# A change to a kernel

A Trainium2 kernel in raw Bass. Each change is traced through the code before it is run; then its result is given, and at the end why.

## The inputs

The reference program's inputs, by name, type and shape:

~~~text
L0_attn_a_u: float32 [1, 2048, 256]
L0_attn_a_W_in: float32 [1288, 256]
L0_attn_a_conv_w: float32 [768, 4]
L0_attn_a_conv_b: float32 [768]
L0_attn_a_dt_bias: float32 [8]
L0_attn_a_A_log: float32 [8]
L0_attn_a_Dp: float32 [8]
L0_attn_a_norm_w: float32 [512]
L0_attn_a_W_out: float32 [256, 512]
L0_attn_b_norm1_w: float32 [256]
L0_attn_b_left_W: float32 [256, 256]
L0_attn_b_left_b: float32 [256]
L0_attn_b_right_W: float32 [256, 256]
L0_attn_b_right_b: float32 [256]
L0_attn_b_conv_w: float32 [4, 256]
L0_attn_b_conv_b: float32 [256]
L0_attn_b_ga_W: float32 [256, 256]
L0_attn_b_ga_b: float32 [256]
L0_attn_b_gx_W: float32 [256, 256]
L0_attn_b_gx_b: float32 [256]
L0_attn_b_a_param: float32 [256]
L0_attn_b_out_W: float32 [256, 256]
L0_attn_b_out_b: float32 [256]
L0_attn_b_norm2_w: float32 [256]
L0_attn_b_up1_W: float32 [256, 768]
L0_attn_b_up1_b: float32 [768]
L0_attn_b_up2_W: float32 [256, 768]
L0_attn_b_up2_b: float32 [768]
L0_attn_b_down_W: float32 [768, 256]
L0_attn_b_down_b: float32 [256]
L0_ffn_router_w: float32 [256, 8]
L0_ffn_gate_w: float32 [8, 256, 512]
L0_ffn_up_w: float32 [8, 256, 512]
L0_ffn_down_w: float32 [8, 512, 256]
~~~

## The kernel

This version passes the check below. Parts that the changes do not touch are left out, as marked.

~~~python
from contextlib import ExitStack
import numpy as np
import concourse.bass as bass
from concourse import mybir
F32 = mybir.dt.float32
I32 = mybir.dt.int32
U32 = mybir.dt.uint32
ALU = mybir.AluOpType
ACT = mybir.ActivationFunctionType
AX = mybir.AxisListType
P = 128
TOKENS, D = 2048, 256
KD = D // P
NT = TOKENS // P
NS = NT // 2
ST = 2 * P
# ... lines 17 to 23 left out
E, FI = 8, 512
# ... lines 25 to 28 left out
ROOM = NT
MEAN, RSTD, PROB, ID = D, D + 1, D + 2, D + 3
ROW = D + 4
# ... lines 32 to 37 left out
def wait_apart(e, passed, sem, value):
    e.wait_ge(sem, value)
    e.sem_inc(passed, 1)
class Memory:
# ... lines 42 to 47 left out
    def sem(self, name):
        return self.ctx.enter_context(self.nc.semaphore(name))
class Phase(Memory):
    def __init__(self, nc, ctx):
        super().__init__(nc, ctx)
        self.sems, self.loop_sems, self.reserved = [], [], {}
    def sem(self, name):
        self.sems.append(super().sem(name))
        return self.sems[-1]
    def loop_sem(self, name):
        if name in self.reserved:
            return self.reserved.pop(name)
        self.loop_sems.append(self.sem(name))
# ... lines 61 to 73 left out
    def clear(self, e):
        for s in self.sems:
            e.sem_clear(s)
def make_constants(m, zeros, zeros_made, cum):
# ... lines 78 to 91 left out
    ready, filled = m.sem("const_ready"), m.sem("const_filled")
# ... lines 93 to 125 left out
def router_stage(m, c, w, x, r, slots_in, tag, bank, x_wait, pe_wait_x, pe_wait_rank,
# ... lines 127 to 143 left out
    passed_v, passed_g, scattered = m.sem(tag + "passed_v"), m.sem(tag + "passed_g"), r["scattered"][tag]
# ... lines 145 to 258 left out
    def pool_scatter(g, s, q=0):
# ... lines 260 to 263 left out
        for t in range(2):
            g.indirect_dma_start(slots_in[:, :], bass.IndirectOffsetOnAxis(pos_i[:, t:t + 1], 0),
# ... lines 266 to 276 left out
def group_stage(m, c, r, R, tag, bank, pe_wait_bank):
# ... lines 278 to 293 left out
    counts_ps, group_step = m.sem(tag + "counts_ps"), m.sem(tag + "group_step")
# ... lines 295 to 331 left out
def mamba_phase(nc, a, c, w, x, r, slots_in, x_loaded, load_router, load_expert_part, fill_slots, later_loop_sems):
    ident, tri_le, tri_gt, ones = c["ident"], c["tri_le"], c["tri_gt"], c["ones"]
    with ExitStack() as ctx:
        m = Phase(nc, ctx)
        sb, sem = m.sb, m.sem
# ... lines 337 to 371 left out
        win_loaded = [sem(f"win_loaded{k}") for k in range(3)]
        win_ps, win_done = sem("win_ps"), sem("win_done")
        wout_loaded, wout_ps, wout_done = sem("wout_loaded"), sem("wout_ps"), sem("wout_done")
        par_loaded, par_done, waits_passed = sem("par_loaded"), sem("par_done"), sem("waits_passed")
        part_done, soft_loaded, soft_step, soft_exp = (sem(n) for n in "part_done soft_loaded soft_step soft_exp".split())
        cs_out, csb_in = sem("cs_out"), [sem(f"csb_in{q}") for q in range(2)]
# ... lines 378 to 393 left out
        R = router_stage(
            m, c, w, x, r, slots_in, "ra_", b[0], rows_of=lambda s: xn[s % 2], rows_free=rows_free, direct=True, rank_bank=b[6],
# ... lines 396 to 398 left out
        pe_group, dve_group = group_stage(m, c, r, R, "ra_", b[1],
# ... lines 400 to 779 left out
        def dve_conv(v, s, g, taps=(2, 1, 0)):
            bank = xbc_bank(s, g)[:, :].rearrange("p (j t) -> p j t", j=2)
            for tap in taps:
# ... lines 783 to 1072 left out
            load_router(sp)
            sp.dma_start(r["a_param"][:, :], a["a_param"].rearrange("(k p) -> p k", p=P), allow_slow_non_contiguous=True).then_inc(
                soft_loaded, 16)
        def scalar_loads(act):
            load_x(act, 0)
            act.dma_start(conv_w[:, :, :], a["conv_w"].rearrange("(r p) w -> p r w", p=P)).then_inc(par_loaded, 16)
            for dst, src in ((conv_b, "conv_b"), (norm_w, "norm_w")):
                act.dma_start(dst[:, :], a[src].rearrange("(r p) -> p r", p=P), allow_slow_non_contiguous=True).then_inc(par_loaded, 16)
            for dst, src in ((dt_bias, "dt_bias"), (neg_a, "A_log"), (d_skip, "Dp")):
                act.dma_start(dst[:, :], a[src].partition_broadcast(P)).then_inc(par_loaded, 16)
            for t in range(1, 4):
                load_x(act, t)
        m.start_loop_sems((sync_loads, scalar_loads), later_loop_sems)
        with nc.Block() as block:
            @block.sync
            def _(sp):
                for k in range(3):
                    sp.wait_ge(win_loaded[k], 16 * (1 + (k == 2)))
                sp.wait_ge(wout_loaded, 16)
                for t in range(4):
                    sp.wait_ge(x_loaded[t], 16)
                sp.wait_ge(par_loaded, 16 * 6)
                load_expert_part(sp, 1)
                sp_cs_out(sp, 0)
                sp_csb(sp, 0)
                sp_csb(sp, 1)
                fill_slots(sp, 0)
                sp_csb(sp, 2)
                sp_csb(sp, 3)
                load_expert_part(sp, 2)
                sp_cs_out(sp, 1)
                sp_csb(sp, 4)
                sp_csb(sp, 5)
                load_expert_part(sp, 3)
                for g in range(6, NT):
                    sp_csb(sp, g)
                    if g - 5 < NS:
                        fill_slots(sp, g - 5)
                sp.wait_ge(L_done, after(NT))
                load_expert_part(sp, 4)
            @block.tensor
            def _(pe):
                pe.wait_ge(c["ready"], 3)
                pe_setup(pe)
                pe.wait_ge(w["loaded"][0], 16)
                pe_before(pe)
                for s in range(NS):
                    pe_slot(pe, s, 0)
                    pe_slot(pe, s, 1)
                pe_end(pe)
            @block.scalar
            def _(act):
                act_setup(act)
                act_before(act)
                for s in range(NS):
                    act_slot_0(act, s)
                    act_slot_1(act, s)
                act_end(act)
            @block.vector
            def _(v):
                v.wait_ge(c["ready"], 3)
                dve_stats(v, 0, 4)
                dve_setup(v)
                dve_before(v)
                for s in range(NS):
                    dve_slot_0(v, s)
                    dve_slot_1(v, s)
                dve_end(v)
            @block.gpsimd
            def _(g_):
                c["fill"](g_)
                pool_before(g_)
                for s in range(NS):
                    pool_slot(g_, s, 0)
                    pool_slot(g_, s, 1)
                pool_end(g_)
    return m
class MoeSems:
    def __init__(self, m, tag):
        self.loop_sems = [m.sem(tag + n) for n in (
# ... lines 1153 to 1159 stand in the diff
        sb = m.sb
        b = m.banks(tag + "b")
        table, rows, small_i = r["table"], r["rows"], r["small_i"]
        xin, xres, xs = sb(tag + "xin", [P, ROW]), sb(tag + "xres", [P, ROW]), sb(tag + "xs", [P, D])
        xT = sb(tag + "xT", [P, KD, P])
        sg, h, yout = (sb(tag + n, [P, s]) for n, s in (("sg", FI), ("h", FI), ("y", D)))
        hT, token = sb(tag + "hT", [P, KF, P]), sb(tag + "token", [P, 1], U32)
        rows_now = [sb(f"{tag}rows_now{q}", [P, 1], U32) for q in range(2)]
        waits_passed, waits_passed_g = sems.waits_passed, sems.waits_passed_g
        xin_loaded, xres_loaded, y_stored = sems.xin_loaded, sems.xres_loaded, sems.y_stored
        (picked, picked_again, xs_done, xT_ps, xT_done, gu_ps, sg_done, h_done, hT_ps, hT_done, y_ps,
         y_done) = sems.loop_sems
        def load_count(e):
            return e.value_load(small_i[0:1, 0:1], min_val=NT, max_val=NT + E - 1)
        def tiles(e, up, down, fixed=2):
            up(e, 0)
            for s in range(1, fixed):
                up(e, s, lambda: down(e, s - 1))
            count = load_count(e)
            with e.Fori(fixed, count) as s:
                up(e, s, lambda: down(e, s - 1))
            down(e, e.value_load(small_i[0:1, 2:3], min_val=NT - 1, max_val=NT + E - 2))
        def expert_of(e, s):
            return e.value_load(table[0:1, bass.ds(s, 1)], min_val=0, max_val=E - 1)
        def pe_x(pe, s):
            pe.wait_ge(xs_done, after(s + 1))
            pe.wait_ge(xT_done, after(s))
            for k in range(KD):
                last = pe.transpose(b[0][:, k * P:(k + 1) * P], xs[:, k * P:(k + 1) * P], ident[:, :])
            last.then_inc(xT_ps, 1)
        def pe_up(pe, s, between=lambda: None):
            ex = expert_of(pe, s)
            pe.wait_ge(xT_done, after(s + 1))
            for bank, name in ((b[1], "gate"), (b[2], "up")):
                for k in range(KD):
                    last = pe.matmul(bank[:, :], xT[:, k, :], w[name][:, bass.ds(ex, 1), k, :].rearrange("p a f -> p (a f)"),
                                     start=(k == 0), stop=(k == KD - 1))
                last.then_inc(gu_ps, 1)
            pe_x(pe, s + 1)
            between()
            pe.wait_ge(h_done, after(s + 1))
            for k in range(KF):
                last = pe.transpose(b[3][:, k * P:(k + 1) * P], h[:, k * P:(k + 1) * P], ident[:, :])
            last.then_inc(hT_ps, 1)
        def pe_down(pe, s):
            ex = expert_of(pe, s)
            pe.wait_ge(hT_done, after(s + 1))
            pe.wait_ge(y_done, after(s * 2))
            for k in range(KF):
                last = pe.matmul(b[4][:, 0:D], hT[:, k, :], w["down"][:, bass.ds(ex, 1), k, :].rearrange("p a f -> p (a f)"),
                                 start=(k == 0), stop=(k == KF - 1))
            last.then_inc(y_ps, 1)
        def act_x(act, s):
            act.wait_ge(xT_ps, after(s + 1))
            act.activation(xT[:, :, :].rearrange("p k t -> p (k t)"), b[0][:, 0:D], ACT.Copy).then_inc(xT_done, 1)
        def act_up(act, s, between=lambda: None):
            act.wait_ge(gu_ps, after(s * 2 + 1))
            act.wait_ge(h_done, after(s))
            act.activation(sg[:, :], b[1][:, :], ACT.Silu).then_inc(sg_done, 1)
            act_x(act, s + 1)
            if isinstance(s, int) and 0 <= s - (NT - len(scales)) < len(scales):
                scales[s - (NT - len(scales))](act)
        def dve_x(v, s):
            v.wait_ge(xin_loaded, s * 16 + 16)
            v.wait_ge(xT_ps, after(s))
            v.tensor_scalar(xs[:, :], xin[:, 0:D], xin[:, MEAN:MEAN + 1], xin[:, RSTD:RSTD + 1], ALU.subtract,
                            ALU.mult).then_inc(xs_done, 1)
            dve_pick(v, s + 1)
        def dve_pick(v, s):
            v.tensor_copy(rows_now[0][:, :], rows[:, bass.ds(s, 1)]).then_inc(picked, 1)
        def dve_pick_again(v, s):
            v.tensor_copy(rows_now[1][:, :], rows[:, bass.ds(s, 1)]).then_inc(picked_again, 1)
        def dve_up(v, s, between=lambda: None):
            dve_x(v, s + 1)
            v.wait_ge(sg_done, after(s + 1))
            v.wait_ge(gu_ps, after(s * 2 + 2))
            v.wait_ge(hT_ps, after(s))
            v.tensor_tensor(h[:, :], sg[:, :], b[2][:, :], ALU.mult).then_inc(h_done, 1)
            between()
            v.wait_ge(hT_ps, after(s + 1))
            v.wait_ge(y_ps, after(s))
            v.tensor_copy(hT[:, :, :].rearrange("p k t -> p (k t)"), b[3][:, :]).then_inc(hT_done, 1)
        def dve_down(v, s):
            v.wait_ge(y_ps, after(s + 1))
            v.wait_ge(xres_loaded, s * 16 + 16)
            if not isinstance(s, int) or s:
                v.wait_ge(y_stored, s * 16)
            v.tensor_copy(token[:, :], xres[:, ID:ID + 1]).then_inc(y_done, 1)
            dve_pick_again(v, s + 1)
            v.scalar_tensor_tensor(out=yout[:, :], in0=b[4][:, 0:D], scalar=xres[:, PROB:PROB + 1], in1=xres[:, 0:D],
                                   op0=ALU.mult, op1=ALU.add).then_inc(y_done, 1)
        def pool_load(g, s):
            g.wait_ge(xs_done, after(s))
            wait_apart(g, waits_passed_g, picked, after(s + 1))
            g.indirect_dma_start(xin[:, :], None, slots_in[:, :], bass.IndirectOffsetOnAxis(rows_now[0][:, 0:1], 0)).then_inc(
                xin_loaded, 16)
        def pool_load_again(g, s):
            g.wait_ge(y_done, after(s * 2))
            wait_apart(g, waits_passed_g, picked_again, after(s + 1))
            g.indirect_dma_start(xres[:, :], None, slots_in[:, :], bass.IndirectOffsetOnAxis(rows_now[1][:, 0:1], 0)).then_inc(
                xres_loaded, 16)
        def pool_store(g, s):
            wait_apart(g, waits_passed_g, y_done, after(s * 2 + 2))
            g.indirect_dma_start(dst, bass.IndirectOffsetOnAxis(token[:, 0:1], 0), yout[:, :], None).then_inc(y_stored, 16)
        def pool_tile(g, s):
            pool_load(g, s + 2)
            if isinstance(s, int) and not s:
                return
            pool_load_again(g, s)
            pool_store(g, s - 1)
        with nc.Block() as block:
            @block.tensor
            def _(pe):
                for s in w["loaded"][1:]:
                    pe.wait_ge(s, 16)
                pe_x(pe, 0)
                tiles(pe, pe_up, pe_down)
            @block.scalar
            def _(act):
                act.activation(sg[:, 0:1], c["eps"][:, 0:1], ACT.Silu)
                act_x(act, 0)
                tiles(act, act_up, lambda *_: None, NT if scales else 2)
            @block.vector
            def _(v):
                dve_pick(v, 0)
                dve_pick_again(v, 0)
                dve_x(v, 0)
                tiles(v, dve_up, dve_down)
            @block.gpsimd
            def _(g):
                g.wait_ge(r["scattered"][rows_from], 32 * NS)
                pool_load(g, 0)
                pool_load_again(g, 0)
                pool_load(g, 1)
                g.memset(r["cum"][:, :, :], 0.0)
                early = max(1, -(-len(prepare) // PIECES))
                assert early <= NT
                for s in range(early):
                    pool_tile(g, s)
                    for piece in prepare[s * PIECES:(s + 1) * PIECES]:
                        piece(g)
                with g.Fori(early, load_count(g)) as s:
                    pool_tile(g, s)
# ... lines 1303 to 1308 stand in the diff
                    then(sp)
                wait_apart(sp, waits_passed, xres_loaded, stores)
                wait_apart(sp, waits_passed, xin_loaded, stores + 32)
def griffin_weights(m, a):
    w, loads = {}, []
    for name, rows, cols in (("left_W", D, D), ("right_W", D, D), ("ga_W", D, D), ("gx_W", D, D), ("out_W", D, D),
                             ("up1_W", D, F), ("up2_W", D, F), ("down_W", F, D)):
        w[name] = m.sb("g_" + name, [P, rows // P, cols])
        loads.append((w[name][:, :, :], a[name].rearrange("(k p) f -> p k f", p=P)))
    for name, n in (("norm1_w", KD), ("left_b", KD), ("right_b", KD), ("g_conv_b", KD), ("ga_b", KD), ("gx_b", KD),
                    ("norm2_w", KD), ("up1_b", KU), ("up2_b", KU)):
        w[name] = m.sb("g_" + name, [P, n])
        loads.append((w[name][:, :], a[name].rearrange("(k p) -> p k", p=P)))
    w["g_conv_w"] = m.sb("g_conv_w", [P, TAPS, KD])
    loads.append((w["g_conv_w"][:, :, :], a["g_conv_w"].rearrange("t (k p) -> p t k", p=P)))
    for name in ("out_b", "down_b"):
        w[name] = m.sb("g_" + name, [P, D])
        loads.append((w[name][:, :], a[name].partition_broadcast(P)))
    w["tap_b"] = m.sb("g_tap_b", [P, KD])
    return w, loads
def prepare_griffin_weights(w, n_loads, loaded, prepared, scaled):
    def taps(g):
        g.wait_ge(loaded, 16 * n_loads)
        g.tensor_tensor(w["tap_b"][:, :], w["g_conv_w"][:, TAPS - 1, :], w["right_b"][:, :], ALU.mult).then_inc(prepared, 1)
        g.wait_ge(prepared, 1)
        g.tensor_tensor(w["tap_b"][:, :], w["tap_b"][:, :], w["g_conv_b"][:, :], ALU.add).then_inc(prepared, 1)
        for name in ("ga_b", "gx_b"):
            g.tensor_scalar(w[name][:, :], w[name][:, :], 0.5, None, ALU.mult).then_inc(prepared, 1)
    def scale(name, norm, k):
        def piece(act):
            act.wait_ge(loaded, 16 * n_loads)
            act.activation(w[name][:, k, :], w[name][:, k, :], ACT.Copy, scale=w[norm][:, k:k + 1]).then_inc(scaled, 1)
        return piece
    return [taps], [scale(name, norm, k) for name, norm in (
        ("left_W", "norm1_w"), ("right_W", "norm1_w"), ("up1_W", "norm2_w"), ("up2_W", "norm2_w")) for k in range(KD)]
GRIFFIN_SEMS = [*("g_" + n for n in GRIFFIN_STEPS), *("rg_" + n for n in ROUTER_STEPS)]
def griffin_phase(nc, m, c, w, experts, x, r, slots_in, load_x1):
    ident = c["ident"]
    with ExitStack() as ctx:
        m.ctx = ctx
        sb, sem, loop_sem = m.sb, m.sem, m.loop_sem
        b = m.banks("gb")
        stats, mv, rstd, veps = (sb("g_" + n, s) for n, s in (
            ("stats", [P, 2, 6]), ("mv", [P, 2, 2]), ("rstd", [P, 2, 1]), ("veps", [P, 2, 1])))
        unit, s1, eps8 = sb("g_unit", [P, 2, 1]), sb("g_s1", [P, 2, 1]), sb("g_eps8", [P, 2])
        xl, xlb = sb("g_xl", [P, 2, D]), [sb(f"g_xlb{q}", [P, 2, D]) for q in range(2)]
        xn, xnT = sb("g_xn", [P, 2, D]), sb("g_xnT", [P, KD, ST])
        left = [sb(f"g_left{q}", [P, KD, ST]) for q in range(2)]
        rpre, xcv = sb("g_rpre", [P, KD, TAPS - 1 + ST]), sb("g_xcv", [P, KD, ST])
        tr, ti, a, tl, a2, u = (sb("g_" + n, [P, KD, ST]) for n in "tr ti a tl a2 u".split())
        carry = sb("g_carry", [P, KD])
        prod = [sb(f"g_prod{q}", [P, KD, ST]) for q in range(2)]
        sp4, sp4n = r["sp4"], r["sp4n"]
        x1, x1n, x1nT = sb("g_x1", [P, 2, D]), sb("g_x1n", [P, 2, D]), sb("g_x1nT", [P, KD, ST])
        ms, mse, s2 = sb("g_ms", [P, 2]), sb("g_mse", [P, 2]), sb("g_s2", [P, 2])
        sq = sb("g_sq", [P, 2, D], mybir.dt.bfloat16)
        gl = [sb(f"g_gl{j}", [P, ST]) for j in range(3)]
        up_banks = (b[4], b[6], b[7])
        mT = sb("g_mT", [P, KU, ST])
        S = {n: loop_sem("g_" + n) for n in GRIFFIN_STEPS}
        R = router_stage(m, c, experts, x, r, slots_in, "rg_", b[5],
                         x_wait=lambda v, s: v.wait_ge(S["x_done"], after(s + 1)),
                         pe_wait_x=lambda pe, s: None,
                         pe_wait_rank=lambda pe, s: None, rank_bank=b[0])
        pe_group, dve_group = group_stage(m, c, r, R, "rg_", b[3],
                                          lambda pe: pe.wait_ge(S["x_done"], after(NS)))
        eps_made, passed_v, passed_g = (sem("g_" + n) for n in "eps_made passed_v passed_g".split())
        xt2 = lambda s: x[:, bass.ds(2 * s, 2), :]
        row2 = lambda ap: ap.unsqueeze(1).to_broadcast([P, 2, D])
        def pe_transposes(pe, bank, src, done):
            for t in range(2):
                for k in range(KD):
                    last = pe.transpose(bank[:, k * ST + t * P:k * ST + (t + 1) * P], src[:, t, k * P:(k + 1) * P], ident[:, :])
            last.then_inc(done, 1)
        def pe_features(pe, bank, weight, rhs):
            for j in range(KD):
                for k in range(KD):
                    last = pe.matmul(bank[:, j * ST:(j + 1) * ST], w[weight][:, k, j * P:(j + 1) * P], rhs[:, k, :],
                                     start=(k == 0), stop=(k == KD - 1))
            return last
# ... lines 1389 to 1480 left out
        def act_A2(act, s, q):
            act.wait_ge(S["tl_done"], after(2 * s))
            act.wait_ge(S["u_done"], after(s))
            for n, (dst, bias) in enumerate(((tr, "ga_b"), (ti, "gx_b"))):
                act.wait_ge(S["gate_ps"], at(s, 2, n + 1))
                for j in range(KD):
                    act.activation(dst[:, j, :], b[1 + n][:, j * ST:(j + 1) * ST], ACT.Tanh, scale=0.5,
                                   bias=w[bias][:, j:j + 1]).then_inc(S["gates_done"], 1)
        def act_A3(act, s, q):
# ... lines 1490 to 1492 left out
            for dst, func, by, done in ((a, ACT.Exp, sp4, "a_done"), (tl, ACT.Tanh, sp4n, "tl_done")):
                for j in range(KD):
                    act.activation(dst[:, j, :], tr[:, j, :], func, scale=by[:, j:j + 1], bias=by[:, j:j + 1]).then_inc(
# ... lines 1496 to 1499 left out
        def act_sq(act, s):
            act.wait_ge(S["x1_done"], after(s + 1))
            act.wait_ge(S["mse_done"], after(s))
            for t in range(2):
                act.activation(sq[:, t, :], x1[:, t, :], ACT.Square, scale=D ** -0.5, accum_out=ms[:, t:t + 1]).then_inc(
# ... lines 1505 to 1602 left out
        def dve_x1(v, s, q):
# ... lines 1604 to 1606 left out
            v.tensor_tensor(x1[:, :, :].rearrange("p t d -> p (t d)"), b[5][:, :], xlb[q][:, :, :].rearrange("p t d -> p (t d)"),
                            ALU.add).then_inc(S["x1_done"], 1)
        def dve_x1n(v, s):
# ... lines 1610 to 1612 left out
            for t in range(2):
                v.tensor_scalar(x1n[:, t, :], x1[:, t, :], s2[:, t:t + 1], None, ALU.mult).then_inc(S["x1n_done"], 1)
# ... lines 1615 to 1684 left out
        def pool_xadd(g, s):
            wait_apart(g, passed_g, S["xdb_done"], after(s + 1))
            g.tensor_tensor(xt2(s), xt2(s), x1[:, :, :], ALU.add).then_inc(S["xadd_done"], 1)
# ... lines 1688 to 1700 left out
            if behind:
                R2(g, s - 1, 1 - q)
                R3(g, s - 1, 1 - q)
                R["pool_scatter"](g, s - 1, 1 - q)
        def pool_end(g):
            R["pool"][3](g, NS - 2, 0)
            for piece in (*R["pool"][:3], R["pool_scatter"]):
                piece(g, NS - 1, 1)
        def program(e, first, body, end):
            for piece, s in first:
                piece(e, s, s)
            body(e, 0, 0, 2, False)
            with e.Fori(0, NS // 2 - 2) as i:
                body(e, 2 * i + 1, 1, 2, True)
                body(e, 2 * i + 2, 0, 2, True)
            for s in range(NS - 3, NS):
                body(e, s, s % 2, min(2, NS - 1 - s), True)
            end(e)
        with nc.Block() as block:
            @block.sync
            def _(sp):
                load_x1(sp, 2, NS)
            @block.tensor
            def _(pe):
                program(pe, ((pe_A0, 0), (pe_right, 0), (pe_left, 0), (pe_A0, 1), (pe_A2, 0), (pe_right, 1)), pe_body, pe_end)
            @block.scalar
            def _(act):
                program(act, ((act_A0, 0), (act_right, 0), (act_left, 0), (act_A0, 1), (act_A2, 0), (act_A3, 0), (act_root, 0),
                              (act_right, 1)), act_body,
                        act_end)
            @block.vector
            def _(v):
                dve_setup(v)
                program(v, (*((piece, s) for s in range(2) for piece in (dve_stats, dve_xl, dve_xn)), (dve_conv, 0), (dve_q, 0),
                            (dve_scan, 0)), dve_body, dve_end)
                v.wait_ge(R["noted"], after(NS))
            @block.gpsimd
            def _(g):
                g.memset(eps8[:, :], 1e-8).then_inc(eps_made, 1)
                g.wait_ge(eps_made, 1)
                program(g, ((pool_norm, 0), (pool_norm, 1), (pool_biases, 0), (pool_biases, 1)), pool_body, pool_end)
_PARTS = {"u": "L0_attn_a_u", "W_in": "L0_attn_a_W_in", "conv_w": "L0_attn_a_conv_w", "conv_b": "L0_attn_a_conv_b",
          "dt_bias": "L0_attn_a_dt_bias", "A_log": "L0_attn_a_A_log", "Dp": "L0_attn_a_Dp",
          "norm_w": "L0_attn_a_norm_w", "W_out": "L0_attn_a_W_out",
          "router": "L0_ffn_router_w", "gate": "L0_ffn_gate_w", "up": "L0_ffn_up_w", "down": "L0_ffn_down_w",
          "g_conv_w": "L0_attn_b_conv_w", "g_conv_b": "L0_attn_b_conv_b"}
_PARTS.update({n: "L0_attn_b_" + n for n in (
    "norm1_w left_W left_b right_W right_b ga_W ga_b gx_W gx_b a_param out_W out_b norm2_w up1_W up1_b up2_W up2_b "
    "down_W down_b").split()})
def build(nc, a, out):
    with ExitStack() as ctx:
        m = Memory(nc, ctx)
        r = {"x": m.sb("x", [P, NT, ROW]), "onehot": m.sb("onehot", [P, NT, E]), "pos": m.sb("pos", [P, NT]),
             "cum": m.sb("cum", [P, 2, E]), "need": m.sb("need", [P, E]), "ends": m.sb("ends", [P, E]),
             "table": m.sb("table", [1, MAXT], I32), "rows": m.sb("rows", [P, MAXT], U32), "small_i": m.sb("small_i", [1, 3], I32),
             "a_param": m.sb("a_param", [P, KD]), "soft": m.sb("soft", [P, 8, KD]), "sp4": m.sb("sp4", [P, KD]),
             "sp4n": m.sb("sp4n", [P, KD]),
             "scattered": {tag: m.sem(tag + "scattered") for tag in ("ra_", "rg_")},
             "x1_in": [m.sem(f"x1_in{s}") for s in range(NS)]}
        x = r["x"][:, :, 0:D]
        x_loaded = [m.sem(f"x_loaded{t}") for t in range(4)]
        zeros, zeros_made, slots_filled = m.sb("zeros", [P, ROW]), m.sem("zeros_made"), m.sem("slots_filled")
        r["slots_filled"] = slots_filled
        c = make_constants(m, zeros, zeros_made, r["cum"])
        c["csd"] = nc.dram_tensor("csd", (NT * NH, P), F32).ap()
        w = {"router": m.sb("router", [P, KD, E]), "gate": m.sb("gate", [P, E, KD, FI]), "up": m.sb("up", [P, E, KD, FI]),
             "down": m.sb("down", [P, E, KF, D]), "loaded": [m.sem(f"experts_loaded{k}") for k in range(5)]}
        slots_in = nc.dram_tensor("slots_in", (E * ROOM * P, ROW), F32).ap()
        x1 = nc.dram_tensor("x1", (TOKENS, D), F32).ap()
        def load_expert_part(sp, k):
            name = (None, "gate", "up", "down", "down")[k]
            e0, e1 = ((0, E), (0, E), (0, E), (0, E - 2), (E - 2, E))[k]
            sp.dma_start(w[name][:, e0:e1, :, :], a[name][e0:e1, :, :].rearrange("e (k p) f -> p e k f", p=P)).then_inc(
                w["loaded"][k], 16)
        def fill_slots(sp, k):
            sp.wait_ge(zeros_made, 1)
            if k:
                sp.wait_ge(slots_filled, 32 * k)
            rooms = slots_in.rearrange("(e t p) d -> p e t d", e=E, p=P)
            for t in range(2):
                sp.dma_start(rooms[:, :, 2 * k + t, :], zeros[:, :].unsqueeze(1).to_broadcast([P, E, ROW])).then_inc(slots_filled, 16)
        def load_router(sp):
            sp.dma_start(w["router"][:, :, :], a["router"].rearrange("(k p) e -> p k e", p=P)).then_inc(w["loaded"][0], 16)
        moe_sems = {tag: MoeSems(m, tag) for tag in ("f1_", "f2_")}
        mamba = mamba_phase(nc, a, c, w, x, r, slots_in, x_loaded, load_router, load_expert_part, fill_slots,
                            [s for sems in moe_sems.values() for s in sems.loop_sems])
        gw, loads = griffin_weights(m, a)
        griffin_loaded = m.sem("griffin_loaded")
        def load_griffin(dst, src):
            def piece(g):
                g.dma_start(dst, src, allow_slow_non_contiguous=True).then_inc(griffin_loaded, 16)
            return piece
        def load_x1(sp, s0, s1):
            for s in range(s0, s1):
                sp.dma_start(x[:, 2 * s:2 * s + 2, :], x1[s * ST:(s + 1) * ST, :].rearrange("(r p) d -> p r d", p=P)).then_inc(
                    r["x1_in"][s], 16)
# ... lines 1797 to 1808 stand in the diff
    import numpy as _np
    import concourse.bacc as _bacc
    from concourse import mybir as _mybir
    from concourse.bass_utils import run_bass_kernel_spmd as _run
    nc = _bacc.Bacc("TRN2", target_bir_lowering=False, num_devices=1)
    arrays, args = {}, {}
    for short, name in _PARTS.items():
        v = _np.ascontiguousarray(inputs[name])
        arrays[f"in_{name}_dram"] = v
        args[short] = nc.dram_tensor(f"in_{name}_dram", v.shape, _mybir.dt.from_np(v.dtype), kind="ExternalInput").ap()
    out = nc.dram_tensor("out_0_dram", (1, TOKENS, D), _mybir.dt.float32, kind="ExternalOutput").ap()
    build(nc, args, out)
    r = _run(nc, [arrays], core_ids=[0])
    return r.results[0]["out_0_dram"]
~~~

## The check

Each version is built for the chip and then run in the instruction-level simulator with its race detector on. The run must end, and the outputs must be finite and agree with the reference within bounds. A version can fail by a data race, a semaphore race, a deadlock, NaN or inf, wrong values, a read of memory that it has not written, or a refusal by the build. The simulator fills memory that was never written with NaN and refuses most reads of bytes that still belong to an earlier tile.

## Change 1, to the kernel above

~~~diff
--- before.py
+++ after.py
@@ -1153,7 +1153,7 @@
             "picked picked_again xs_done xT_ps xT_done gu_ps sg_done h_done hT_ps hT_done y_ps y_done").split()]
         self.xin_loaded, self.xres_loaded, self.y_stored = (m.sem(tag + n) for n in "xin_loaded xres_loaded y_stored".split())
         self.waits_passed, self.waits_passed_g = (m.sem(tag + n) for n in "waits_passed waits_passed_g".split())
-def moe_phase(nc, c, w, slots_in, dst, r, rows_from, tag, sems, prepare=(), scales=(), then=None):
+def moe_phase(nc, c, w, slots_in, dst, r, rows_from, tag, sems, prepare=(), scales=(), aside=None, then=None):
     ident = c["ident"]
     with ExitStack() as ctx:
         m = Phase(nc, ctx)
@@ -1303,6 +1303,8 @@
                 pool_store(g, g.value_load(small_i[0:1, 2:3], min_val=NT - 1, max_val=NT + E - 2))
             @block.sync
             def _(sp):
+                if aside:
+                    aside(sp)
                 stores = sp.value_load(small_i[0:1, 1:2], min_val=16 * NT, max_val=16 * (NT + E - 1))
                 wait_apart(sp, waits_passed, y_stored, stores)
                 if then:
@@ -1797,12 +1799,13 @@
         griffin = Phase(nc, ctx)
         griffin.reserve(GRIFFIN_SEMS)
         def start_griffin(g):
+            mamba.clear(g)
             for s in griffin.loop_sems:
                 g.sem_inc(s, START)
         griffin_prepared = m.sem("griffin_prepared")
         taps, scales = prepare_griffin_weights(gw, len(loads), griffin_loaded, griffin_prepared, m.sem("griffin_scaled"))
-        pieces = [*(load_griffin(dst, src) for dst, src in loads), mamba.clear, start_griffin, *taps]
-        moe_phase(nc, c, w, slots_in, x1[:, :], r, "ra_", "f1_", moe_sems["f1_"], prepare=pieces, scales=scales, then=lambda sp: load_x1(sp, 0, 2))
+        pieces = [*(load_griffin(dst, src) for dst, src in loads), *taps]
+        moe_phase(nc, c, w, slots_in, x1[:, :], r, "ra_", "f1_", moe_sems["f1_"], prepare=pieces, scales=scales, aside=start_griffin, then=lambda sp: load_x1(sp, 0, 2))
         griffin_phase(nc, griffin, c, gw, w, x, r, slots_in, load_x1)
         moe_phase(nc, c, w, slots_in, out[0, :, :], r, "rg_", "f2_", moe_sems["f2_"])
 def kernel(**inputs):
~~~

### Trace

1. The hunks in order.
   - `moe_phase` gains an argument `aside=None`.
   - The sync block calls `aside(sp)` first, ahead of the `value_load` of `stores`.
   - `start_griffin` now begins with `mamba.clear(g)`, then adds START to each of `griffin.loop_sems`. It is passed as `aside` to the first MoE phase. `mamba.clear` and `start_griffin` leave `pieces`, so they move from Pool to SP.
   - No buffer, bank or shape changes.

2. Are the instructions legal on SP? `clear` issues `e.sem_clear(s)`, and `start_griffin` issues `g.sem_inc(s, START)` with `g` bound to `sp`. SP already executes `sem_inc` inside `wait_apart(sp, waits_passed, ...)`. The Trainium skill describes SyncE as the engine for barriers and semaphore operations, so these operations suit it.

3. Does the clear overtake Mamba work that still needs a semaphore? It used to sit on Pool behind several tiles; now it is SP's first work in the block. Mamba's five programs sit in one `nc.Block()`, closed before `moe_phase` opens another. The MoE block already depends on that boundary: `dve_pick(v, 0)` writes `rows_now[0]` with no wait, and ACT writes `sg[:, 0:1]` at once, both in space that Mamba's closed ExitStack may have returned. A boundary that let another engine lag would already corrupt those buffers.

4. Can a late DMA increment a cleared semaphore? SP waits for `win_loaded`, `wout_loaded`, `x_loaded` and `par_loaded` (16 * 6) inside the Mamba block. The scatter increments `r["scattered"][tag]`, made by `Memory`, and `slots_filled` is also a `Memory` semaphore; neither is in `mamba.sems`. The users of `cs_out` and `csb_in` and the wait for `soft_loaded` are left out. Apart from the `a_param` load on `soft_loaded`, whose wait is left out, the printed lines show no DMA left on a Phase semaphore.

5. Does the clear wipe semaphores live in the MoE phase? `MoeSems(m, tag)` is built with the `Memory` object, so the 12 loop semaphores, `xin_loaded`, `xres_loaded`, `y_stored` and the two `waits_passed` are outside `mamba.sems`. They are also created before `mamba_phase`, while none of its semaphores is free, so no number is shared.

6. Can a semaphore created after Mamba's exit have one of its numbers? Candidates that the first MoE block touches are `griffin_loaded`, the reserved Griffin names, `griffin_prepared` and `griffin_scaled`.
   - `griffin_loaded`: the old order issued 20 load DMAs and cleared afterwards on Pool. Sharing would have erased part of 16 * 20 = 320 and hung `g.wait_ge(loaded, 16 * n_loads)`. It is therefore not shared.
   - Griffin loop semaphores: clear precedes START on the same SP queue, and users run in the next block.
   - `griffin_prepared`: Pool increments it and waits for 1 in `taps`. Formerly the clear came earlier on Pool; now nothing orders SP's clear with that wait. If the number is shared, this is a semaphore race. Allocation and `reserve` are left out, so sharing is not shown.
   - `griffin_scaled`: ACT increments it, and no printed line waits on it.

7. What happens to Pool's schedule? Loads number 8 + 9 + 1 + 2 = 20, so `prepare` falls from 23 pieces to 21 with `taps`. `early = max(1, -(-len(prepare) // PIECES))` can only stay or shrink, so `early <= NT` holds. With early at least 1, tile 0 stays static. First trip: `pool_load(g, 2)`, return. Tile 1: load 3, load again 1, store 0. A middle tile 8: load 10, load again 8, store 7. The last store still comes from the `value_load`. `taps` remains after all load pieces, and the 320 it needs is produced by DMAs already issued.

8. Can SP hang or delay others? `aside` contains no wait. Then SP waits for `y_stored`, runs `load_x1(sp, 0, 2)`, and waits for `xres_loaded` at `stores` and for `xin_loaded` at `stores + 32`, as before. No MoE engine waits for the clear or START. The second call leaves `aside` None, and `if aside:` skips it.

9. Does Griffin start with the right counts? SP's clears and increments all precede its closing waits in the MoE block, and Griffin's users start after that block. START is added once per loop semaphore, since the Pool piece is gone.

10. Weighing: the riskiest point is the clear becoming unordered with `griffin_prepared` on Pool, harmful only if that number came from Mamba's set. No printed line establishes that. The phase boundary covers Mamba's own uses, and `mamba.clear(g)` before `g.sem_inc(s, START)` covers Griffin's. The forecast is a pass, with a semaphore race as the main alternative.

Verdict before the run: it passes the check (chance of passing: 69 in 100).

### Result

The version failed with a semaphore race.

~~~text
SemaphoreRace: Pool (I-4832) increments semaphore 197:griffin_prepared from 0 to 1 but is not ordered after SP (I-4946), which cleared it: on hardware the increment may land before that and be discarded.
~~~

## Trying a fix

Step 6 named this hazard. The message confirms the sharing: SP's `mamba.clear(g)` cleared semaphore 197 (I-4946), and Pool's increment of `griffin_prepared` from 0 to 1 (I-4832) is unordered with it. Pool must wait for the clear; ACT's `griffin_scaled` increments have the same gap.

~~~diff
--- before.py
+++ after.py
@@ -1329,6 +1329,7 @@
     w["tap_b"] = m.sb("g_tap_b", [P, KD])
     return w, loads
-def prepare_griffin_weights(w, n_loads, loaded, prepared, scaled):
+def prepare_griffin_weights(w, n_loads, loaded, prepared, scaled, cleared):
     def taps(g):
+        g.wait_ge(cleared, 1)
         g.wait_ge(loaded, 16 * n_loads)
         g.tensor_tensor(w["tap_b"][:, :], w["g_conv_w"][:, TAPS - 1, :], w["right_b"][:, :], ALU.mult).then_inc(prepared, 1)
@@ -1339,4 +1340,5 @@
     def scale(name, norm, k):
         def piece(act):
+            act.wait_ge(cleared, 1)
             act.wait_ge(loaded, 16 * n_loads)
             act.activation(w[name][:, k, :], w[name][:, k, :], ACT.Copy, scale=w[norm][:, k:k + 1]).then_inc(scaled, 1)
@@ -1803,6 +1805,8 @@
             for s in griffin.loop_sems:
                 g.sem_inc(s, START)
+            g.sem_inc(moe_sems["f1_"].waits_passed, 1)
         griffin_prepared = m.sem("griffin_prepared")
-        taps, scales = prepare_griffin_weights(gw, len(loads), griffin_loaded, griffin_prepared, m.sem("griffin_scaled"))
+        taps, scales = prepare_griffin_weights(gw, len(loads), griffin_loaded, griffin_prepared, m.sem("griffin_scaled"),
+                                               moe_sems["f1_"].waits_passed)
         pieces = [*(load_griffin(dst, src) for dst, src in loads), *taps]
         moe_phase(nc, c, w, slots_in, x1[:, :], r, "ra_", "f1_", moe_sems["f1_"], prepare=pieces, scales=scales, aside=start_griffin, then=lambda sp: load_x1(sp, 0, 2))
~~~

SP increments `waits_passed` after its clears, and Pool and ACT wait for 1 before touching `griffin_prepared` and `griffin_scaled`. That semaphore predates Mamba, so the clear cannot reach it, and SP's later increments follow the counted one in its queue. `aside` waits for nothing, so no cycle arises, and no allocation moves. The remaining risk is another unordered use of a cleared number, or the detector not carrying order from the clears to the increment. A pass is likely. Chance of passing: 86 in 100.

The patched version passed the check.

The pass confirms that SP's signal on `waits_passed` orders Pool's `griffin_prepared` increments after the clear, which cures the reported fault; the patched version was not run on a chip. The clear and START stay on SP. Given up is the freedom of `taps` and the `scale` pieces to start before SP's clears and START increments. ACT's wait was not tested alone, and no message shows that `griffin_scaled` shares a number.

## Why change 1 failed

The deciding rule is the message's: an increment that belongs to a semaphore's new use must be ordered after the clear of that semaphore. Before the change, `mamba.clear` stood ahead of `*taps` in `pieces`, so Pool's program order supplied that order. `g.wait_ge(loaded, 16 * n_loads)` orders Pool behind its own loads, not behind SP.

A chip is exposed. The Trainium skill's architecture page says that engines run in parallel and synchronize only through semaphores. A clear between the increment and `g.wait_ge(prepared, 1)` would hang Pool. A value left by Mamba could let that wait pass early. SP's early place in the block makes a late clear unlikely but does not exclude it (not run).

The trace in hindsight. Step 6 reached the exact pair, "nothing orders SP's clear with that wait", then set it aside with "sharing is not shown", and step 10 forecast a pass.

The printed code gave more weight to sharing. `m.sem("griffin_prepared")` follows the exit of Mamba's `ExitStack`, and the list `mamba.clear, start_griffin, *taps` put a clear of dead semaphores ahead of their possible new owners. The exact number is not printed, but the lost order needed an argument that sharing was impossible, and none was given.

Step 6 also dismissed `griffin_scaled` because no printed line waits on it. The message objects to an increment unordered after a clear, wait or not. Whether its number was shared is not shown; the patched version orders its increments after the clear too. The inference that `griffin_loaded` is not shared holds. Step 8's "No MoE engine waits for the clear" was the missing order itself, read as reassurance.

To carry over. When a bulk semaphore clear moves to another engine, list every semaphore created after the cleared ones were released. Each that may reuse a number needs its increments and waits ordered after the clear, or must be created before the release.
